# Causal attention block followed by top-2 mixture-of-experts feed-forward with shared expert

A Trainium2 kernel in Tile, and a series of changes to it. Each change is traced through the code, then its result is given.

The kernel keeps the residual stream in `xacc`, normalizes it in four groups of 512 tokens and runs eight head pairs of rotary causal attention with operands split into high and low parts for TensorE. Each group is then normalized again and routed to two of eight experts, and indirect DMAs scatter its rows into the DRAM tile `self.xs`, where each expert owns a region of `STR` rows that starts at its index times `STR`. The expert loop loads 128-row tiles of `self.xs` at row numbers held in registers, runs the gated feed-forward in five staggered stages and scatters the weighted results into `self.y`. Tables built from the routing counts name the tiles: table `a` 17 of the tiles already full after three groups, table `b` the rest. Tile orders everything by tracked accesses and slot releases, except where the code declares that an instruction does not depend on a named group.

## The inputs

The reference program's inputs, by name, type and shape:

~~~text
L0_attn_x: float32 [8, 256, 256]
L0_attn_wq: float32 [256, 16, 128]
L0_attn_wk: float32 [256, 16, 128]
L0_attn_wv: float32 [256, 16, 128]
L0_attn_wo: float32 [16, 128, 256]
L0_ffn_gate_w: float32 [8, 256]
L0_ffn_w1: float32 [8, 256, 176]
L0_ffn_w3: float32 [8, 256, 176]
L0_ffn_w2: float32 [8, 176, 256]
L0_ffn_sw1: float32 [256, 352]
L0_ffn_sw3: float32 [256, 352]
L0_ffn_sw2: float32 [352, 256]
~~~

## The kernel

This version passes the check below.

~~~python
import math
from contextlib import ExitStack, nullcontext
import concourse.bass as bass
import concourse.tile as tile
from concourse import mybir
from concourse.masks import make_identity
from concourse._compat import with_exitstack
F16 = mybir.dt.float16
F32 = mybir.dt.float32
FR = mybir.dt.float32r
BF = mybir.dt.bfloat16
I32 = mybir.dt.int32
U32 = mybir.dt.uint32
AF = mybir.ActivationFunctionType
ALU = mybir.AluOpType
PSUM = bass.MemoryType.PSUM
P = 128
D = 256
ROW = D + 4
B = 8
S = 256
NH = 16
NT = B * S
NBLK = NT // P
NPAIR = NH // 2
EPS = 1e-5
QS = 32.0
VS = 32.0
PS_ = 1024.0
OS = 32.0
WS = 1024.0
NEG = -1e30
class Attn:
    def __init__(self, ctx, tc, x, wpk, rope):
        nc = self.nc = tc.nc
        self.tc = tc
        self.x, self.wpk = x, wpk
        cp = self.cp = ctx.enter_context(tc.tile_pool(name="cp", bufs=1))
        self.sm = ctx.enter_context(tc.tile_pool(name="sm", bufs=2))
        self.wq = ctx.enter_context(tc.tile_pool(name="wq", bufs=2, side="right"))
        self.pj = tc.alloc_tile_pool(name="pj", bufs=2, side="right", reuse_waits="tile")
        self.wk = tc.alloc_tile_pool(name="at", bufs=2, reuse_waits="tile")
        self.dp = ctx.enter_context(tc.tile_pool(name="dr", bufs=1, space=bass.MemoryType.DRAM))
        self.ps = ctx.enter_context(tc.tile_pool(name="ps", bufs=2, space=PSUM))
        self.pp = tc.alloc_tile_pool(name="pp", bufs=PJB, space=PSUM, reuse_waits="tile")
        self.xacc = cp.tile([P, NBLK, D], F32, tag="xacc", name="xacc")
        self.ident = cp.tile([P, P], F32, tag="ident", name="ident")
        make_identity(nc, self.ident)
        self.rope = self.pj.tile([P, 3, S], F32, tag="rope", name="rope", bufs=1)
        self.mask = self.wk.tile([P, 2 * P], BF, tag="mask", name="mask", bufs=1)
        nc.gpsimd.memset(self.mask, 0.0)
        nc.gpsimd.affine_select(
            out=self.mask[:, P:], in_=self.mask[:, P:], pattern=[[-1, P]], compare_op=ALU.is_ge, fill=NEG, base=0,
            channel_multiplier=1,
        )
        xv = x.rearrange("(n p) d -> p n d", p=P)
        for p in range(4):
            nc.sync.dma_start(out=self.xacc[:, 4 * p : 4 * p + 4, :], in_=xv[:, 4 * p : 4 * p + 4, :])
            if p == 0:
                self.load_w(0)
        nc.scalar.dma_start(out=self.rope, in_=rope)
        self.pow_ = cp.tile([P, 4], F32, tag="pow", name="pow_")
        nc.gpsimd.memset(self.pow_, -0.5)
        self.xT = [None] * 4
        self.proj_done = False
    def norm(self, p, rows=None):
        nc, sm = self.nc, self.sm
        mv = sm.tile([P, 4, 2], F32, tag="mv", name=f"mv{p}")
        xb = self.xacc[:, 4 * p : 4 * p + 4, :]
        for j in range(4):
            st = sm.tile([P, 6], F32, tag="st", name=f"st{p}_{j}")
            nc.vector.bn_stats(out=st, in_=xb[:, j, :])
            nc.vector.bn_aggr(out=mv[:, j, :], in_=st)
            if j % 2:
                yield
        va = sm.tile([P, 4], F32, tag="va", name=f"va{p}")
        nc.vector.tensor_scalar(va, mv[:, :, 1], EPS, None, ALU.add)
        r = sm.tile([P, 4], F32, tag="rs", name=f"rs{p}")
        nc.gpsimd.tensor_tensor(r, va, self.pow_, ALU.pow)
        t = sm.tile([P, 4], F32, tag="rt", name=f"rt{p}")
        nc.vector.tensor_tensor(t, r, va, ALU.mult)
        nc.vector.scalar_tensor_tensor(t, t, -0.5, r, ALU.mult, ALU.mult)
        nc.vector.scalar_tensor_tensor(r, t, 1.5, r, ALU.add, ALU.mult)
        if rows is None:
            xn = sm.tile([P, 4, ROW], F32, tag="xn", name=f"xn{p}", bufs=4)
        else:
            xn = rows
        yield
        for j in range(4):
            nc.vector.tensor_scalar(
                xn[:, j, 0:D], xb[:, j, :], mv[:, j, 0:1], r[:, j : j + 1], ALU.subtract, ALU.mult
            )
            if j % 2:
                yield
        xh = self.cp.tile([P, 2, 512], FR, tag="xh", name=f"xh{p}", bufs=4)
        xl = self.cp.tile([P, 2, 512], FR, tag="xl", name=f"xl{p}", bufs=4)
        for c in range(2):
            pt = self.bank(None if rows is None else p, [P, 512], f"xt{p}_{c}")
            for j in range(4):
                nc.tensor.transpose(pt[:, j * P : (j + 1) * P], xn[:, j, c * P : (c + 1) * P], self.ident)
            nc.scalar.copy(out=xh[:, c, :], in_=pt)
            nc.vector.tensor_tensor(xl[:, c, :], pt, xh[:, c, :].bitcast(F32), ALU.subtract)
            yield
        self.xT[p] = (xh, xl)
    def bank(self, p, shape, name):
        if p is None:
            return self.pp.tile(shape, F32, tag="proj", name=name)
        if p == 3:
            return self.ps.tile(shape, F32, tag="s", name=name, bufs=SB)
        if BANK == "pw":
            return self.ps.tile(shape, F32, tag="pw", name=name, bufs=PWB)
        if self.proj_done:
            return self.pp.tile(shape, F32, tag="xt", name=name, bufs=2)
        return self.pp.tile(shape, F32, tag="proj", name=name)
    def load_w(self, hp):
        nc = self.nc
        self.wst = self.pj.tile([P, 2048], F32, tag="wst", name=f"wst{hp}", bufs=1)
        nc.sync.dma_start(out=self.wst, in_=self.wpk[hp])
    def split(self, hi, lo, src, eng=None):
        nc = self.nc
        nc.scalar.copy(out=hi, in_=src)
        (eng or nc.gpsimd).tensor_tensor(lo, src, hi.bitcast(F32), ALU.subtract)
    def split_w(self, hp):
        nc = self.nc
        w = self.wq.tile([P, 2, 1536], FR, tag="w", name=f"w{hp}")
        o = self.wk.tile([P, 2, 512], F16, tag="wo", name=f"wo{hp}", bufs=WOB)
        for c in range(3):
            sl = slice(512 * c, 512 * c + 512)
            self.split(w[:, 0, sl], w[:, 1, sl], self.wst[:, sl])
        nc.scalar.activation(o[:, 0, :], self.wst[:, 1536:], AF.Copy, scale=WS)
        nc.vector.scalar_tensor_tensor(o[:, 1, :], self.wst[:, 1536:], WS, o[:, 0, :], ALU.mult, ALU.subtract)
        self.w[hp], self.o[hp] = w, o
    def proj(self, hp, p, ch):
        nc, wk, ps = self.nc, self.wk, self.ps
        xh, xl = self.xT[p]
        if ch == 0:
            self.units[hp, p] = u = {"w": self.w[hp], "o": self.o[hp]}
            u["ri"] = self.pj.tile([P, 2, 2, 2, 512], F16, tag="ri", name=f"ri{hp}_{p}", bufs=1)
        u = self.units[hp, p]
        wh, wl = u["w"][:, 0, :], u["w"][:, 1, :]
        if ch < 4:
            t, m = divmod(ch, 2)
            ri = u["ri"]
            if m == 0:
                u["xy"] = self.pj.tile([P, 4, 512], F32, tag="xy", name=f"xy{hp}_{p}_{t}", bufs=2)
            xy = u["xy"]
            pp = self.pp.tile([P, 512], F32, tag="proj", name=f"pp{hp}_{p}_{t}{m}")
            o = t * 256 + m * 128
            i = 0
            for c in range(2):
                for a, b in ((wh, xh), (wh, xl), (wl, xh)):
                    nc.tensor.matmul(
                        pp, a[:, c * 768 + o : c * 768 + o + 128], b[:, c, :], start=i == 0, stop=i == 5
                    )
                    i += 1
            def rot(eng, dst, src, tab):
                k = dst.shape[1]
                eng.tensor_tensor(
                    dst.rearrange("p a (b s) -> p a b s", b=2),
                    src.rearrange("p (a b s) -> p a b s", a=1, b=2).broadcast_to([P, k, 2, S]),
                    tab.rearrange("p a (b s) -> p a b s", b=1).broadcast_to([P, k, 2, S]),
                    ALU.mult,
                )
            if m == 0:
                rot(nc.vector, xy[:, 0:4:3, :], pp, self.rope[:, 0:2, :])
            elif OFF[t] == 0:
                rot(nc.vector, xy[:, 1:3, :], pp, self.rope[:, 0:3:2, :])
            else:
                p2 = self.pj.tile([P, 512], F32, tag="p2", name=f"p2{hp}_{p}_{t}", bufs=1)
                nc.scalar.copy(out=p2, in_=pp)
                if OFF[t] == 1:
                    rot(nc.vector, xy[:, 1:2, :], pp, self.rope[:, 0:1, :])
                    rot(nc.gpsimd, xy[:, 2:3, :], p2, self.rope[:, 2:3, :])
                else:
                    rot(nc.gpsimd, xy[:, 1:3, :], p2, self.rope[:, 0:3:2, :])
            if m == 1:
                r = self.pj.tile([P, 2, 512], F32, tag="r", name=f"r{hp}_{p}_{t}", bufs=2)
                nc.gpsimd.tensor_tensor(r, xy[:, 0:2, :], xy[:, 2:4, :], ALU.add)
                nc.scalar.copy(out=ri[:, :, t, 0, :], in_=r)
                nc.gpsimd.tensor_tensor(ri[:, :, t, 1, :], r, ri[:, :, t, 0, :], ALU.subtract)
            if ch == 3:
                u["qk"] = []
                for h in range(2):
                    d = wk.tile([P, 2, 2, 512], F16, tag="qk", name=f"qk{hp}_{p}_{h}", bufs=4)
                    for m in range(2):
                        nc.sync.dma_start(out=d[64 * m : 64 * m + 64], in_=ri[64 * h : 64 * h + 64, m])
                    u["qk"].append(d)
            return
        g = ch - 4
        if g == 0:
            u["vh"] = wk.tile([P, 4, D], F16, tag="vh", name=f"vh{hp}_{p}")
            u["vl"] = wk.tile([P, 4, D], F16, tag="vl", name=f"vl{hp}_{p}")
        vh, vl = u["vh"], u["vl"]
        pv = self.pp.tile([P, 2, D], F32, tag="proj", name=f"pv{hp}_{p}_{g}")
        for j in range(2):
            tb = 2 * g + j
            i = 0
            for c in range(2):
                for a, b in ((xh, wh), (xh, wl), (xl, wh)):
                    nc.tensor.matmul(
                        pv[:, j, :],
                        a[:, c, tb * P : tb * P + P],
                        b[:, c * 768 + 512 : c * 768 + 768],
                        start=i == 0,
                        stop=i == 5,
                    )
                    i += 1
        nc.scalar.activation(vh[:, 2 * g : 2 * g + 2, :], pv, AF.Copy, scale=VS)
        nc.vector.scalar_tensor_tensor(
            vl[:, 2 * g : 2 * g + 2, :], pv, VS, vh[:, 2 * g : 2 * g + 2, :], ALU.mult, ALU.subtract
        )
    QB = ((0, 128), (128, 384))
    def scores(self, u, n, k):
        nc, wk, ps = self.nc, self.wk, self.ps
        sc = -1.0 / math.sqrt(128.0) / (QS * QS)
        h, b = divmod(k, 2)
        d = u["qk"][h]
        s = ps.tile([P, 384], F32, tag="s", name=f"s{n}", bufs=SB)
        o = b * S
        for q, (lo, hi) in enumerate(self.QB):
            for i, (x, y) in enumerate(((0, 0), (0, 1), (1, 0))):
                nc.tensor.matmul(
                    s[:, lo:hi],
                    d[:, 0, x, o + q * P : o + q * P + P],
                    d[:, 1, y, o : o + hi - lo],
                    start=i == 0,
                    stop=i == 2,
                )
        l = wk.tile([P, 384], F32, tag="l", name=f"l{n}", bufs=LB)
        mx = wk.tile([P, 2], F32, tag="mx", name=f"mx{n}", bufs=4)
        sm = wk.tile([P, 2], F32, tag="sm", name=f"sm{n}", bufs=4)
        rs = wk.tile([P, 2], F32, tag="rc", name=f"rc{n}", bufs=4)
        for q, (lo, hi) in enumerate(self.QB):
            nc.vector.tensor_tensor_reduce(
                l[:, lo:hi], s[:, lo:hi], self.mask[:, 256 - (hi - lo) :], sc, 3e38, ALU.add, ALU.min,
                mx[:, q : q + 1],
            )
        for q, (lo, hi) in enumerate(self.QB):
            nc.scalar.activation(
                l[:, lo:hi], l[:, lo:hi], AF.Exp, bias=mx[:, q : q + 1], scale=-1.0,
                accum_out=sm[:, q : q + 1],
            )
        nc.vector.reciprocal(rs, sm)
        nc.vector.tensor_scalar(rs, rs, PS_, None, ALU.mult)
        t = wk.tile([P, 2, 384], F16, tag="t", name=f"t{n}", bufs=TB)
        for q, (lo, hi) in enumerate(self.QB):
            r = rs[:, q : q + 1]
            nc.scalar.activation(t[:, 0, lo:hi], l[:, lo:hi], AF.Copy, scale=r)
            nc.vector.scalar_tensor_tensor(t[:, 1, lo:hi], l[:, lo:hi], r, t[:, 0, lo:hi], ALU.mult, ALU.subtract)
        tt = wk.tile([P, 2, 384], F16, tag="tt", name=f"tt{n}", bufs=TTB)
        nc.sync.dma_start_transpose(
            out=tt.rearrange("p a (b q) -> p (a b) q", b=3), in_=t.rearrange("p a k -> p (a k)")
        )
        u["t", k] = tt[:, 0, :], tt[:, 1, :]
    def values(self, u, n, k):
        nc, wk, ps = self.nc, self.wk, self.ps
        h, b = divmod(k, 2)
        if b == 0:
            u["po"] = ps.tile([P, 2, S], F32, tag="po", name=f"po{n}", bufs=POB)
        if k == 0:
            u["oh"] = wk.tile([P, 2, 512], F16, tag="oh", name=f"oh{n}", bufs=OHB)
            u["ol"] = wk.tile([P, 2, 512], F16, tag="ol", name=f"ol{n}", bufs=OHB)
        po, (th, tl), vh, vl = u["po"], u["t", k], u["vh"], u["vl"]
        hs = slice(h * P, h * P + P)
        i = 0
        blk = ((0, 0, 256, 0), (1, 256, 384, 128))
        for x, y, bl in ((vh, th, blk), (vl, th, blk), (vh, tl, blk)):
            for kb, lo, hi, q in bl:
                nc.tensor.matmul(
                    po[:, b, q:256], x[:, 2 * b + kb, hs], y[:, lo:hi], start=i == 0, stop=i == 5,
                )
                i += 1
        if b == 1:
            pf = po.rearrange("p b s -> p (b s)")
            oh, ol = u["oh"][:, h, :], u["ol"][:, h, :]
            nc.scalar.activation(oh, pf, AF.Copy, scale=OS / (VS * PS_))
            nc.vector.scalar_tensor_tensor(ol, pf, OS / (VS * PS_), oh, ALU.mult, ALU.subtract)
    def outproj(self, us, n, p, g):
        nc, ps = self.nc, self.ps
        pw = ps.tile([P, 2, D], F32, tag="pw", name=f"pw{n}{g}", bufs=PWB)
        for j in range(2):
            tb = 2 * g + j
            ops = [
                (a[:, h, tb * P : tb * P + P], u["o"][:, w, h * 256 : h * 256 + 256])
                for u in us
                for a, w in ((u["oh"], 0), (u["oh"], 1), (u["ol"], 0))
                for h in range(2)
            ]
            for i, (a, b) in enumerate(ops):
                nc.tensor.matmul(pw[:, j, :], a, b, start=i == 0, stop=i == len(ops) - 1)
        xs = self.xacc[:, 4 * p + 2 * g : 4 * p + 2 * g + 2, :]
        nc.vector.scalar_tensor_tensor(xs, pw, 1.0 / (OS * WS), xs, ALU.mult, ALU.add)
    def run(self):
        self.units = {}
        self.w, self.o = {}, {}
        uk = [(hp, p) for hq in range(0, NPAIR, 2) for p in range(4) for hp in (hq, hq + 1)]
        chunks = [(i, c) for i in range(len(uk)) for c in range(6)]
        ci = 0
        def nextchunk():
            nonlocal ci
            if ci >= len(chunks):
                return
            i, c = chunks[ci]
            hp, p = uk[i]
            ci += 1
            if c == 0:
                if p == 0:
                    self.split_w(hp)
                    if hp + 1 < NPAIR:
                        self.load_w(hp + 1)
                if i + 1 == len(uk):
                    self.last_unit()
                if hp == 0:
                    list(self.norm(p))
            self.proj(hp, p, c)
            if ci == len(chunks):
                self.pj.release()
                self.pp.release()
                self.proj_done = True
                self.after_proj()
        for _ in range(LEAD):
            nextchunk()
        def stage(i, name, k):
            if not 0 <= i < len(uk):
                return
            hp, p = uk[i]
            u = self.units[hp, p]
            n = f"{hp}_{p}_{k}"
            if name == "A":
                self.scores(u, n, k)
            elif name == "C":
                self.values(u, n, k)
            else:
                j, i = i, i - 1 + i % 2
                if i > 0:
                    if j == i if i >= len(uk) - EARLY else j - i == k:
                        us = [self.units[uk[i - 1]], self.units[uk[i]]]
                        self.outproj(us, n, uk[i][1], k)
        slots = SLOTS
        todo, bg = [], 0
        for i in range(len(uk) + 1):
            for sl in slots:
                for d, name, k in sl:
                    if i + d < len(uk):
                        stage(i + d, name, k)
                nextchunk()
                bg += BG
                while bg >= 1:
                    bg -= 1
                    with self.tc.high_priority(offset=HP):
                        if todo and next(todo[0], self) is self:
                            todo.pop(0)
            for n in range(len(uk) - 8, len(uk) - 2):
                if n % 2 and i == n + (1 if n >= len(uk) - EARLY else 2):
                    todo.append(self.second(uk[n][1]))
        self.wk.release()
        with self.tc.high_priority(offset=HP):
            for g in todo:
                list(g)
    def last_unit(self):
        pass
    def after_proj(self):
        pass
    def second(self, p):
        yield
def _slots(text):
    return [[(-w.count("-"), w[0], int(w[1])) for w in sl.split()] for sl in text.split("|")]
SLOTS = _slots("C1- A0|C2- A1|C3- A2|A3|W0- C0|W1-")
LEAD = 10
BG = .5
EARLY = 8
HP, HP3 = 500, 1000
WOB, OHB = 4, 3
SAB = 1
FPOOL = 1, 4
BANK = "proj"
TAIL = 0
XB = 17
LB, TB, TTB = 3, 2, 4
POB, PWB, PJB, SB = 1, 1, 4, 2
OFF = 1, 0
E = 8
FF = 176
FH = 88
STR = NT + P
PADROW = E * STR
NTILE = 39
NFULL = 17
NCST = 2 * E + E * E + NBLK + NTILE
BIG = 1 << 20
class Block(Attn):
    def __init__(self, ctx, tc, x, wpk, rope, cst, gT, w13, w2, sw13, sw2, out):
        super().__init__(ctx, tc, x, wpk, rope)
        nc, cp = self.nc, self.cp
        self.gT, self.w13, self.w2, self.sw13, self.sw2, self.out = gT, w13, w2, sw13, sw2, out
        dp = self.dp
        self.xs = dp.tile([PADROW + P, ROW], F32, tag="xs", name="xs")
        self.y = dp.tile([NT, 2, D], F32, tag="y", name="y")
        self.cst = cp.tile([P, NCST], F32, tag="cst", name="cst")
        nc.scalar.dma_start(out=self.cst, in_=cst)
        self.ones = cp.tile([P, P], F16, tag="ones", name="ones")
        nc.gpsimd.memset(self.ones, 1.0)
        self.tri = cp.tile([P, P], F16, tag="tri", name="tri")
        nc.gpsimd.affine_select(
            out=self.tri, in_=self.ones, pattern=[[1, P]], compare_op=ALU.is_gt, fill=0.0, base=0, channel_multiplier=-1
        )
        c = 2 * E + E * E
        self.c_e, self.c_row, self.c_tri = self.cst[:, 0:E], self.cst[:, E : 2 * E], self.cst[:, 2 * E : c]
        self.c_tok, self.c_tile = self.cst[:, c : c + NBLK], self.cst[:, c + NBLK :]
        pad = self.pj.tile([P, ROW], F32, tag="r", name="pad", padded_shape=[P, 1024])
        nc.gpsimd.memset(pad, 0.0)
        nc.gpsimd.memset(pad[:, D : D + 1], float(BIG))
        self.pad = dp.tile([P, ROW], F32, tag="padd", name="padd")
        nc.scalar.dma_start(out=self.pad, in_=pad)
        nc.scalar.dma_start(out=self.xs[PADROW : PADROW + P], in_=pad)
        self.carry = cp.tile([P, 1, E], F16, tag="carry", name="carry")
        nc.vector.tensor_scalar(self.carry[:, 0, :], self.c_row, 1.0 / P, None, ALU.mult)
        gst = cp.tile([P, 2, E], F32, tag="gst", name="gst")
        nc.scalar.dma_start(out=gst, in_=gT)
        self.g = cp.tile([P, 2, 2, E], FR, tag="g", name="g")
        self.split(self.g[:, :, 0, :], self.g[:, :, 1, :], gst)
        self.rows = [None] * 4
        self.pe_ins, self.sp_ins, self.regs = [], [], [None, None]
        self.tabs = []
    def last_unit(self):
        nc = self.nc
        s13 = self.wq.tile([P, 2, 2, 4 * FF], FR, tag="w", name="s13", padded_shape=[P, 2, 2, 768])
        self.s13h, self.s13l = s13[:, 0], s13[:, 1]
        st = self.pj.tile([P, 2, 4 * FF], F32, tag="wst", name="st13", bufs=1, padded_shape=[P, 2, 1024])
        nc.sync.dma_start(out=st, in_=self.sw13)
        self.split(self.s13h, self.s13l, st)
    def after_proj(self):
        tc = self.tc
        self.mw = tc.alloc_tile_pool(name="mw", bufs=2, side="right", reuse_waits="tile")
        self.pp = tc.alloc_tile_pool(name="mp", bufs=2, space=PSUM, reuse_waits="tile")
    def wide_weights(self):
        nc, mw = self.nc, self.mw
        s2 = self.wq.tile([P, 2, 3, 512], FR, tag="w", name="s2")
        self.s2h, self.s2l = s2[:, 0, :, 0:D], s2[:, 1, :, 0:D]
        ah, al = [[s2[:, x, c, D:] for c in range(3)] for x in range(2)]
        a0 = mw.tile([P, 2, 256], FR, tag="sa0", name="sa0", bufs=1)
        self.sa = (ah, al), ([a0[:, 0]] + ah[1:], [a0[:, 1]] + al[1:])
        for c, n in ((0, P), (1, P), (2, 96)):
            st = mw.tile([n, D], F32, tag="st", name=f"st2{c}", bufs=3, padded_shape=[P, 2 * FF])
            nc.sync.dma_start(out=st, in_=self.sw2[c * P : c * P + n])
            self.split(self.s2h[:n, c, :], self.s2l[:n, c, :], st)
        self.w13h = mw.tile([P, 2, E, 2 * FF], FR, tag="w13h", name="w13h", bufs=1)
        self.w13l = mw.tile([P, 2, E, 2 * FF], FR, tag="w13l", name="w13l", bufs=1)
        for e in range(E):
            for c in range(2):
                st = mw.tile([P, 2 * FF], F32, tag="st", name=f"st{e}{c}", bufs=3)
                nc.sync.dma_start(out=st, in_=self.w13[e, :, c, :])
                self.split(self.w13h[:, c, e, :], self.w13l[:, c, e, :], st)
    def second(self, p):
        rows = self.rows[p] = self.sm.tile([P, 4, ROW], F32, tag="xn", name=f"rows{p}", bufs=4)
        self.nc.gpsimd.tensor_copy(rows[:, :, D], self.c_tok[:, 4 * p : 4 * p + 4])
        yield from self.norm(p, rows)
        yield from self.route(p)
    def scatter(self, p, si):
        nc, tc = self.nc, self.tc
        for k in range(2):
            for j in range(4):
                ins = nc.gpsimd.indirect_dma_start(
                    out=self.xs,
                    out_offset=bass.IndirectOffsetOnAxis(ap=si[:, 4 * k + j : 4 * k + j + 1], axis=0),
                    in_=self.rows[p][:, j, :],
                    in_offset=None,
                )
                self.disjoint(ins.ins, p)
                if j % 2:
                    yield
    def disjoint(self, ins, p):
        self.tc.declare_no_dep(ins, group="rows", reason="disjoint rows")
        if p == 3:
            self.tc.declare_no_dep(ins, group="full", reason="full tiles of the earlier groups")
        self.tc.add_to_no_dep_group("rows", ins)
    def fills(self, pc):
        nc, tc, sm = self.nc, self.tc, self.sm
        i0 = sm.tile([1, E], I32, tag="i0", name="i0", bufs=1)
        nc.vector.tensor_copy(i0, pc[0:1, :])
        for e in range(E):
            if e % 4 == 0:
                rows = nc.values_load_multi_w_load_instructions(
                    i0[0:1, e : e + 4], engines=[nc.sync.engine], min_val=0, max_val=(E - 1) * STR + NT,
                    skip_runtime_bounds_check_because="an expert has at most NT rows",
                )[1]
            ins = nc.sync.dma_start(out=self.xs[bass.ds(rows[e % 4], P), :], in_=self.pad)
            self.disjoint(ins.ins, 3)
    def route(self, p):
        nc, sm, ps = self.nc, self.sm, self.ps
        xh, xl = self.xT[p]
        pg = self.bank(p, [P, 4, 2, E], f"pg{p}")
        for j in range(4):
            i = 0
            for c in range(2):
                for a in (xh, xl):
                    nc.tensor.matmul(
                        pg[:, j], a[:, c, j * P : (j + 1) * P], self.g[:, c], start=i == 0, stop=i == 3
                    )
                    i += 1
        lg = sm.tile([P, 4, E], F32, tag="lg", name=f"lg{p}")
        nc.vector.tensor_reduce(lg, pg.rearrange("p j h e -> p j e h"), mybir.AxisListType.X, ALU.add)
        yield
        mx = sm.tile([P, 4, E], F32, tag="gmx", name=f"gmx{p}")
        ix = sm.tile([P, 4, E], U32, tag="gix", name=f"gix{p}")
        for j in range(4):
            nc.vector.max(out=mx[:, j, :], in_=lg[:, j, :])
            nc.vector.max_index(out=ix[:, j, :], in_max=mx[:, j, :], in_values=lg[:, j, :])
        oh = sm.tile([P, 2, 4, E], F16, tag="goh", name=f"goh{p}")
        nc.vector.tensor_tensor(
            oh,
            ix[:, :, 0:2].rearrange("p j (k o) -> p k j o", o=1).broadcast_to([P, 2, 4, E]),
            self.c_e.rearrange("p (k j e) -> p k j e", k=1, j=1).broadcast_to([P, 2, 4, E]),
            ALU.is_equal,
        )
        yield
        pr = self.bank(p, [P, 1, 4, E], f"pr{p}")
        nc.tensor.matmul(pr[:, 0], self.ones, self.carry.broadcast_to([P, 4, E]), start=True, stop=False)
        for k in range(2):
            nc.tensor.matmul(pr[:, 0], self.tri, oh[:, k], start=False, stop=False)
            for j in range(1, 4):
                nc.tensor.matmul(
                    pr[:, 0, j:, :], self.ones, oh[:, k, 0 : 4 - j, :], start=False, stop=k == 1 and j == 3
                )
        th = sm.tile([P, 4, 1], F32, tag="gth", name=f"gth{p}")
        nc.vector.tensor_tensor(th, mx[:, :, 0:1], mx[:, :, 1:2], ALU.subtract)
        nc.scalar.activation(th, th, AF.Tanh, scale=0.5)
        yield
        so = sm.tile([P, 2, 4, E], F32, tag="gso", name=f"gso{p}")
        nc.vector.tensor_tensor(so, oh, pr.broadcast_to([P, 2, 4, E]), ALU.mult)
        si = sm.tile([P, 8], U32, tag="gsi", name=f"gsi{p}", bufs=4)
        sf = sm.tile([P, 8], F32, tag="gsf", name=f"gsf{p}")
        nc.vector.tensor_reduce(sf, so.rearrange("p k j e -> p (k j) e"), mybir.AxisListType.X, ALU.add)
        nc.vector.tensor_copy(si, sf)
        rows = self.rows[p]
        nc.vector.tensor_copy(rows[:, :, D + 1 : D + 2], ix[:, :, 0:1])
        nc.vector.tensor_scalar(rows[:, :, D + 2 : D + 3], th, 0.5, 0.5, ALU.mult, ALU.add)
        nc.vector.tensor_scalar(rows[:, :, D + 3 : ROW], th, -1.0, None, ALU.mult)
        cs = sm.tile([P, 4, E], F16, tag="gcs", name=f"gcs{p}")
        nc.vector.tensor_tensor(cs, oh[:, 0], oh[:, 1], ALU.add)
        nc.vector.tensor_tensor(cs[:, 0:2], cs[:, 0:2], cs[:, 2:4], ALU.add)
        nc.vector.tensor_tensor(self.carry, self.carry, cs[:, 0:1], ALU.add)
        nc.vector.tensor_tensor(self.carry, self.carry, cs[:, 1:2], ALU.add)
        yield
        yield from self.scatter(p, si)
    def counts(self, name):
        pc = self.ps.tile([P, E], F32, tag="s", name=name, bufs=SB)
        self.nc.tensor.matmul(pc, self.ones, self.carry[:, 0, :], start=True, stop=True)
        return pc
    def spread(self, name, n, nt, w, tiles):
        nc, mx = self.nc, self.mx
        cu = mx.tile([P, E, E], F32, tag="cu", name="cu" + name, bufs=1)
        nc.vector.tensor_tensor(
            cu, nt.broadcast_to([P, E, E]), self.c_tri.rearrange("p (a b) -> p a b", a=E), ALU.mult
        )
        ce = mx.tile([P, 1, E], F32, tag="ce", name="ce" + name, bufs=1)
        nc.vector.tensor_reduce(ce[:, 0, :], cu, mybir.AxisListType.X, ALU.add)
        ge = mx.tile([P, 2, n, E], F32, tag="ge", name="ge" + name, bufs=1)
        nc.vector.tensor_tensor(
            ge[:, 0], ce.broadcast_to([P, n, E]),
            tiles.rearrange("p (j o) -> p j o", o=1).broadcast_to([P, n, E]), ALU.is_le,
        )
        nc.vector.tensor_tensor(ge[:, 1], ge[:, 0], w.broadcast_to([P, n, E]), ALU.mult)
        te = mx.tile([P, 2, n], F32, tag="te" + name, name="te" + name, bufs=1)
        nc.vector.tensor_reduce(te, ge, mybir.AxisListType.X, ALU.add)
        return ce, te
    def table(self, name, n, te, first):
        nc, mx, cp = self.nc, self.mx, self.cp
        t = mx.tile([1, 3, n], F32, tag="tr", name="tr" + name, bufs=1)
        nc.vector.tensor_tensor(t[:, 2, :], first, te[0:1, 1, :], ALU.subtract)
        nc.vector.tensor_scalar(t[:, 2, :], t[:, 2, :], float(P), None, ALU.mult)
        nc.vector.scalar_tensor_tensor(t[:, 0, :], te[0:1, 0, :], float(STR), t[:, 2, :], ALU.mult, ALU.add)
        nc.vector.tensor_scalar(t[:, 0, :], t[:, 0, :], float(PADROW), None, ALU.min)
        nc.vector.tensor_scalar(t[:, 1, :], te[0:1, 0, :], float(E - 1), None, ALU.min)
        tab = cp.tile([1, 2, n], I32, tag="tab" + name, name="tab" + name)
        nc.vector.tensor_copy(tab, t[:, 0:2, :])
        self.tabs.append((tab, te[:, 0, :], n))
    def tables_full(self):
        nc, mx = self.nc, self.mx
        pc = self.counts("pca")
        i1 = mx.tile([P, E], I32, tag="i1", name="i1a", bufs=1)
        nf = mx.tile([P, 1, E], F32, tag="nf", name="nf", bufs=1)
        nc.vector.tensor_tensor(i1, pc, self.c_row, ALU.subtract)
        nc.vector.tensor_single_scalar(i1, i1, 7, op=ALU.logical_shift_right)
        nc.vector.tensor_copy(nf[:, 0, :], i1)
        tiles = self.c_tile[:, 0:NFULL]
        ce, te = self.spread("a", NFULL, nf, nf, tiles)
        self.table("a", NFULL, te, tiles[0:1])
        a = self.na = mx.tile([P, E + 1], F32, tag="na", name="na", bufs=1)
        nc.vector.memset(a[:, E:], 0.0)
        nc.vector.tensor_tensor(a[:, 0:E], nf[:, 0, :], ce[:, 0, :], ALU.subtract)
        nc.vector.tensor_scalar(a[:, 0:E], a[:, 0:E], float(NFULL), 0.0, ALU.add, ALU.max)
        nc.vector.tensor_tensor(a[:, 0:E], a[:, 0:E], nf[:, 0, :], ALU.min)
    def tables_rest(self):
        nc, mx = self.nc, self.mx
        pc = self.counts("pcb")
        self.fills(pc)
        i1 = mx.tile([P, E], I32, tag="i1", name="i1b", bufs=1)
        nt = mx.tile([P, 2, 1, E], F32, tag="nt", name="nt", bufs=1)
        nc.vector.scalar_tensor_tensor(i1, pc, 127.0, self.c_row, ALU.add, ALU.subtract)
        nc.vector.tensor_single_scalar(i1, i1, 7, op=ALU.logical_shift_right)
        nc.vector.tensor_copy(nt[:, 1, 0, :], i1)
        a, n = self.na, NTILE - NFULL
        nc.vector.tensor_tensor(nt[:, 0, 0, :], nt[:, 1, 0, :], a[:, 0:E], ALU.subtract)
        nc.vector.tensor_tensor(nt[:, 1, 0, :], nt[:, 1, 0, :], a[:, 1:], ALU.subtract)
        _, te = self.spread("b", n, nt[:, 0], nt[:, 1], self.c_tile[:, 0:n])
        first = mx.tile([1, n], F32, tag="fi", name="fi", bufs=1)
        nc.vector.tensor_scalar(first, self.c_tile[0:1, 0:n], a[0:1, 0:1], None, ALU.add)
        self.table("b", n, te, first)
    def entry(self, eng, kind, i, seq, back):
        b = i >= NFULL
        tab, _, n = self.tabs[b]
        j = i - NFULL * b
        if j % 4 == 0:
            with self.behind(seq, i - back):
                self.regs[kind] = self.nc.values_load_multi_w_load_instructions(
                    tab[:, kind, j : min(j + 4, n)],
                    engines=[eng],
                    min_val=0,
                    max_val=(PADROW, E - 1)[kind],
                    skip_runtime_bounds_check_because="the table is clamped to these bounds",
                )[1]
        return self.regs[kind][j % 4]
    def behind(self, seq, i):
        return self.tc.issue_after(seq[i]) if i >= 0 else nullcontext()
    def expert_weights(self):
        nc, mx = self.nc, self.mx
        self.w2h = mx.tile([FH, 2, E, D], FR, tag="w2h", name="w2h", bufs=1)
        self.w2l = mx.tile([FH, 2, E, D], FR, tag="w2l", name="w2l", bufs=1)
        for e in range(E):
            for c in range(2):
                st = self.mw.tile([FH, D], F32, tag="st", name=f"stb{e}{c}", bufs=3, padded_shape=[P, 2 * FF])
                nc.sync.dma_start(out=st, in_=self.w2[e, :, c, :])
                self.split(self.w2h[:, c, e, :], self.w2l[:, c, e, :], st)
    def expert(self, i, stage):
        nc, mx, ps = self.nc, self.mx, self.ps
        if stage == 0:
            self.tile[i] = u = {}
            x = u["x"] = mx.tile([P, ROW], F32, tag="x", name=f"x{i}", bufs=XB)
            row = self.entry(nc.sync.engine, 0, i, self.sp_ins, 3)
            ins = nc.sync.dma_start(out=x, in_=self.xs[bass.ds(row, P), :]).ins
            self.sp_ins.append(ins)
            if i < NFULL:
                self.tc.add_to_no_dep_group("full", ins)
            return
        u = self.tile[i]
        x = u["x"]
        if stage == 1:
            xt = self.pp.tile([P, 2, P], F32, tag="xt", name=f"ext{i}")
            for c in range(2):
                nc.tensor.transpose(xt[:, c, :], x[:, c * P : (c + 1) * P], self.ident)
            xh = u["xh"] = mx.tile([P, 2, P], FR, tag="xh", name=f"exh{i}", bufs=2)
            xl = u["xl"] = mx.tile([P, 2, P], FR, tag="xl", name=f"exl{i}", bufs=2)
            nc.scalar.copy(out=xh, in_=xt)
            nc.vector.tensor_tensor(xl, xt, xh.bitcast(F32), ALU.subtract)
            b = i >= NFULL
            te = self.tabs[b][1][:, i - NFULL * b : i - NFULL * b + 1]
            u["id"] = mx.tile([P, 1], U32, tag="id", name=f"id{i}", bufs=8)
            nc.vector.scalar_tensor_tensor(
                u["id"], x[:, D + 1 : D + 2], te, x[:, D : D + 1], ALU.not_equal, ALU.add
            )
            w = u["w"] = mx.tile([P, 1], F32, tag="wt", name=f"wt{i}", bufs=8)
            nc.vector.scalar_tensor_tensor(
                w, x[:, D + 1 : D + 2], te, x[:, D + 3 : ROW], ALU.not_equal, ALU.mult
            )
            nc.vector.tensor_tensor(w, w, x[:, D + 2 : D + 3], ALU.add)
        elif stage == 2:
            xh, xl = u["xh"], u["xl"]
            u["e"] = self.entry(nc.tensor.engine, 1, i, self.pe_ins, 3)
            hg = ps.tile([P, 2 * FF], F32, tag="s", name=f"hg{i}", bufs=SB)
            k = 0
            for a, b in ((xh, self.w13h), (xh, self.w13l), (xl, self.w13h)):
                for c in range(2):
                    w = b[:, c].rearrange("p e f -> p (e f)")
                    ins = nc.tensor.matmul(hg, a[:, c, :], w[:, bass.ds(u["e"] * (2 * FF), 2 * FF)], start=k == 0, stop=k == 5)
                    k += 1
            self.pe_ins.append(ins.ins)
            si = u["si"] = mx.tile([P, FF], F32, tag="si", name=f"si{i}", bufs=2)
            nc.scalar.activation(si, hg[:, 0:FF], AF.Silu)
            nc.vector.tensor_tensor(si, si, hg[:, FF:], ALU.mult)
        elif stage == 3:
            at = ps.tile([FH, 2, P], F32, tag="po", name=f"eat{i}", bufs=1)
            for c in range(2):
                nc.tensor.transpose(at[:, c, :], u["si"][:, c * FH : (c + 1) * FH], self.ident)
            ah = u["ah"] = mx.tile([FH, 2, P], FR, tag="ah", name=f"eah{i}", bufs=2)
            al = u["al"] = mx.tile([FH, 2, P], FR, tag="al", name=f"eal{i}", bufs=2)
            nc.scalar.copy(out=ah, in_=at)
            nc.vector.tensor_tensor(al, at, ah.bitcast(F32), ALU.subtract)
        else:
            ah, al = u["ah"], u["al"]
            py = ps.tile([P, D], F32, tag="pw", name=f"py{i}", bufs=1)
            k = 0
            for a, b in ((ah, self.w2h), (ah, self.w2l), (al, self.w2h)):
                for c in range(2):
                    w = b[:, c].rearrange("p e f -> p (e f)")
                    nc.tensor.matmul(py, a[:, c, :], w[:, bass.ds(u["e"] * D, D)], start=k == 0, stop=k == 5)
                    k += 1
            yo = mx.tile([P, D], F32, tag="yo", name=f"yo{i}", bufs=2)
            nc.scalar.activation(yo, py, AF.Copy, scale=u["w"])
            ins = nc.gpsimd.indirect_dma_start(
                out=self.y.rearrange("t k d -> (t k) d"),
                out_offset=bass.IndirectOffsetOnAxis(ap=u["id"], axis=0),
                in_=yo,
                in_offset=None,
                bounds_check=2 * NT - 1,
                oob_is_err=False,
            )
            self.tc.declare_no_dep(ins.ins, group="y", reason="disjoint rows")
            self.tc.add_to_no_dep_group("y", ins.ins)
    def shared(self, u, m):
        nc, mw, ps = self.nc, self.mw, self.ps
        p, g = divmod(u, 2)
        xh, xl = self.xT[p]
        ah, al = self.sa[u % 2]
        if m < 3:
            o, n = ((0, P), (P, P), (2 * P, 96))[m]
            q = self.pp.tile([P, 2, 256], F32, tag="sh", name=f"sp{p}{g}_{m}")
            for t in range(2):
                i = 0
                for c in range(2):
                    for a, b in ((self.s13h, xh), (self.s13h, xl), (self.s13l, xh)):
                        nc.tensor.matmul(
                            q[:n, t, :],
                            a[:, c, t * 2 * FF + o : t * 2 * FF + o + n],
                            b[:, c, 256 * g : 256 * g + 256],
                            start=i == 0,
                            stop=i == 5,
                        )
                        i += 1
            a = mw.tile([P, 256], F32, tag="sa", name=f"sa{p}{g}_{m}", bufs=SAB)
            nc.scalar.activation(a[:n], q[:n, 0, :], AF.Silu)
            nc.vector.tensor_tensor(a[:n], a[:n], q[:n, 1, :], ALU.mult)
            nc.scalar.copy(out=ah[m][:n], in_=a[:n])
            nc.vector.tensor_tensor(al[m][:n], a[:n], ah[m][:n].bitcast(F32), ALU.subtract)
            return
        po = self.pp.tile([P, 2, D], F32, tag="sh", name=f"sy{p}{g}")
        for j in range(2):
            i = 0
            for a, b in ((ah, self.s2h), (ah, self.s2l), (al, self.s2h)):
                for m, n in ((0, P), (1, P), (2, 96)):
                    nc.tensor.matmul(
                        po[:, j, :], a[m][:n, j * P : j * P + P], b[:n, m, :], start=i == 0, stop=i == 8
                    )
                    i += 1
        xs = self.xacc[:, 4 * p + 2 * g : 4 * p + 2 * g + 2, :]
        nc.vector.tensor_tensor(xs, po, xs, ALU.add)
    def finish(self):
        nc, mx = self.nc, self.mx
        ov = self.out.rearrange("(n p) d -> p n d", p=P)
        yv = self.y.rearrange("(n p) k d -> p n (k d)", p=P)
        for p in range(4):
            o = self.xacc[:, 4 * p : 4 * p + 4, :]
            for h in range(2):
                yt = self.sm.tile([P, 2, 2 * D], F32, tag="xn", name=f"yt{p}_{h}", bufs=4, padded_shape=[P, 2, 2 * ROW])
                nc.sync.dma_start(out=yt, in_=yv[:, 4 * p + 2 * h : 4 * p + 2 * h + 2, :])
                x = o[:, 2 * h : 2 * h + 2, :]
                eng = nc.gpsimd if 2 * p + h in FPOOL else nc.vector
                for k in range(2):
                    eng.tensor_tensor(x, x, yt[:, :, k * D : k * D + D], ALU.add)
            nc.scalar.dma_start(out=ov[:, 4 * p : 4 * p + 4, :], in_=o)
    def build(self):
        tc = self.tc
        self.run()
        self.mx = tc.alloc_tile_pool(name="mx", bufs=2, reuse_waits="tile")
        with tc.high_priority(offset=HP3):
            self.tables_full()
        self.tile = {}
        for i in range(NFULL):
            self.expert(i, 0)
        with tc.high_priority(offset=HP3):
            list(self.second(3))
            self.tables_rest()
        self.wide_weights()
        self.expert_weights()
        for r in range(NTILE + 6):
            for st, lag in ((2, 4), (0, 0), (3, 5), (1, 2), (4, 6)):
                if (0 if st else NFULL) <= r - lag < NTILE:
                    self.expert(r - lag, st)
        for u in range(9):
            with tc.issue_after(self.pe_ins[-1]) if u >= 8 - TAIL else nullcontext():
                if u < 8:
                    self.shared(u, 0)
                if u:
                    self.shared(u - 1, 3)
                if u < 8:
                    self.shared(u, 1)
                    self.shared(u, 2)
        self.finish()
        self.mx.release()
        self.mw.release()
        self.pp.release()
@with_exitstack
def block_kernel(ctx: ExitStack, tc: tile.TileContext, *aps):
    Block(ctx, tc, *aps).build()
def layouts(x, wq, wk, wv, wo, gate_w, w1, w3, w2, sw1, sw3, sw2):
    import numpy as np
    x = np.ascontiguousarray(x.reshape(NT, D))
    def qk(w):
        return w.reshape(D, NPAIR, 2, 64, 2).transpose(1, 0, 4, 2, 3).reshape(NPAIR, D, 256)
    wvp = wv.reshape(D, NPAIR, 256).transpose(1, 0, 2)
    pk = np.concatenate([qk(wq), qk(wk), wvp], axis=2)
    pk = pk.reshape(NPAIR, 2, P, 768).transpose(0, 2, 1, 3).reshape(NPAIR, P, 1536)
    wop = wo.reshape(NPAIR, 2, P, D).transpose(0, 2, 1, 3).reshape(NPAIR, P, 512)
    wpk = np.ascontiguousarray(np.concatenate([pk, wop], axis=2))
    half = np.arange(64, dtype=np.float32)
    ts = np.power(np.float32(10000.0), np.float32(2.0) * half / np.float32(128)).astype(np.float32)
    ang = (np.arange(S, dtype=np.float32)[None, :] / ts[:, None]).astype(np.float32)
    c, s = np.cos(ang) * np.float32(QS), np.sin(ang) * np.float32(QS)
    rope = np.stack([c, s, -s], axis=1)
    rope = np.ascontiguousarray(np.concatenate([rope, rope], axis=0).astype(np.float32))
    tok = 2 * np.arange(NT).reshape(NBLK, P).T
    row = [np.arange(E), np.arange(E) * STR, np.tril(np.ones((E, E))).ravel(), None, np.arange(NTILE)]
    cst = np.concatenate([tok if v is None else np.tile(v, (P, 1)) for v in row], axis=1).astype(np.float32)
    def halves(w):
        return np.swapaxes(w.reshape(*w.shape[:-2], 2, -1, w.shape[-1]), -3, -2)
    gT = np.ascontiguousarray(halves(gate_w.T))
    w13 = np.ascontiguousarray(halves(np.concatenate([w1, w3], axis=2)))
    w2p = np.ascontiguousarray(halves(w2))
    sw13 = np.ascontiguousarray(halves(np.concatenate([sw1, sw3], axis=1)))
    return dict(
        x=x, wpk=wpk, rope=rope, cst=cst, gT=gT, w13=w13, w2=w2p, sw13=sw13, sw2=np.ascontiguousarray(sw2)
    )
_INS = [
    "L0_attn_x", "L0_attn_wq", "L0_attn_wk", "L0_attn_wv", "L0_attn_wo", "L0_ffn_gate_w",
    "L0_ffn_w1", "L0_ffn_w3", "L0_ffn_w2", "L0_ffn_sw1", "L0_ffn_sw3", "L0_ffn_sw2",
]
def kernel(**inputs):
    import numpy as np
    import concourse.bacc as bacc
    from concourse.bass_utils import run_bass_kernel_spmd
    arrays = layouts(*[np.asarray(inputs[n]) for n in _INS])
    nc = bacc.Bacc("TRN2", target_bir_lowering=False, num_devices=1)
    args = [
        nc.dram_tensor(n, a.shape, mybir.dt.from_np(a.dtype), kind="ExternalInput").ap() for n, a in arrays.items()
    ]
    args.append(nc.dram_tensor("out", (NT, D), F32, kind="ExternalOutput").ap())
    with tile.TileContext(nc, schedule_with_timeline_sim=True) as tc:
        block_kernel(tc, *args)
    r = run_bass_kernel_spmd(nc, [arrays], core_ids=[0])
    return r.results[0]["out"].reshape(B, S, D)
~~~

## The check

Each version is built for the chip and then run in the instruction-level simulator with its race detector on. The run must end, and the outputs must be finite and agree with the reference within bounds. A version can fail by a data race (a PSUM bank conflict among them), a semaphore race, a deadlock, NaN or inf, wrong values, a read of memory that it has not written, or a refusal by the build. The simulator fills memory that was never written with NaN and refuses most reads of bytes that still belong to an earlier tile. Tile gives a tile its slot at its first write; tiles of one tag take their slots in the order in which the code first writes them, while other ready work may be reordered; a deadlock over slots is found when the kernel is built.

## Change 1, to the kernel above

~~~diff
--- before.py
+++ after.py
@@ -695,7 +695,7 @@
                     w = b[:, c].rearrange("p e f -> p (e f)")
                     nc.tensor.matmul(py, a[:, c, :], w[:, bass.ds(u["e"] * D, D)], start=k == 0, stop=k == 5)
                     k += 1
-            yo = mx.tile([P, D], F32, tag="yo", name=f"yo{i}", bufs=2)
+            yo = mx.tile([P, D], F32, tag="yo", name=f"yo{i}", bufs=3)
             nc.scalar.activation(yo, py, AF.Copy, scale=u["w"])
             ins = nc.gpsimd.indirect_dma_start(
                 out=self.y.rearrange("t k d -> (t k) d"),
~~~

The change raises the `yo` tag in the `mx` pool, which holds each expert tile's scaled output, from two slots to three. Two things are to be checked: whether every `yo` slot is rewritten only after the indirect DMA into `self.y` has read it, and whether the `mx` pool with the third slot fits in SBUF beside the other live pools.

`nc.scalar.activation(yo, py, AF.Copy, scale=u["w"])` writes a slot and the indirect DMA reads it as `in_=yo`. That DMA drops its edges to group `y` alone, whose members are output DMAs; the activation is in no group. A slot is released after every access of its tile, so with three slots the activation of tile i waits for the DMA of tile i - 3. This place holds.

`mx` is allocated after `at` and `pj` are released, beside `cp`, `sm`, `wq` and `mw`. Padded to 32 B per partition, these take 51,328, 18,912, 24,576 and 52,352 B, together 147,168. The Trainium skill's SBUF page gives 224 KiB less 16 KiB of DMA scratch, 212,992 B, which leaves at most 65,824.

In `mx`, `w2h` and `w2l` take 32,768 B, 17 `x` slots of 1,056 B take 17,952, the `xh`, `xl`, `ah` and `al` pairs 8,192, `si` 1,408, `id` and `wt` 512, the table tags 2,624 and `yo` 3,072. The sum is 66,528 B, at least 704 too many, so `mx` cannot be placed.

Verdict: the build refuses it.

Result: the version was refused by the build.

~~~text
ValueError: Not enough space for pool "mx" with 64.96875 kb per partition, max_allocated=0 in MemoryType.SB. There was 64.125 kb per partition left
  Pool allocated at kernel.py:764
  line 838, in kernel: block_kernel(tc, *args)
~~~

## Change 2, to the kernel above

~~~diff
--- before.py
+++ after.py
@@ -375,7 +375,7 @@
 FPOOL = 1, 4
 BANK = "proj"
 TAIL = 0
-XB = 17
+XB = 12
 LB, TB, TTB = 3, 2, 4
 POB, PWB, PJB, SB = 1, 1, 4, 2
 OFF = 1, 0
@@ -470,10 +470,9 @@
                 if j % 2:
                     yield
     def disjoint(self, ins, p):
-        self.tc.declare_no_dep(ins, group="rows", reason="disjoint rows")
-        if p == 3:
-            self.tc.declare_no_dep(ins, group="full", reason="full tiles of the earlier groups")
-        self.tc.add_to_no_dep_group("rows", ins)
+        for g in ("rows", "rows3")[: 1 + (p == 3)]:
+            self.tc.declare_no_dep(ins, group=g, reason="disjoint rows")
+        self.tc.add_to_no_dep_group(g, ins)
     def fills(self, pc):
         nc, tc, sm = self.nc, self.tc, self.sm
         i0 = sm.tile([1, E], I32, tag="i0", name="i0", bufs=1)
@@ -695,7 +694,7 @@
                     w = b[:, c].rearrange("p e f -> p (e f)")
                     nc.tensor.matmul(py, a[:, c, :], w[:, bass.ds(u["e"] * D, D)], start=k == 0, stop=k == 5)
                     k += 1
-            yo = mx.tile([P, D], F32, tag="yo", name=f"yo{i}", bufs=2)
+            yo = mx.tile([P, D], F32, tag="yo", name=f"yo{i}", bufs=3)
             nc.scalar.activation(yo, py, AF.Copy, scale=u["w"])
             ins = nc.gpsimd.indirect_dma_start(
                 out=self.y.rearrange("t k d -> (t k) d"),
@@ -764,17 +763,14 @@
         self.mx = tc.alloc_tile_pool(name="mx", bufs=2, reuse_waits="tile")
         with tc.high_priority(offset=HP3):
             self.tables_full()
-        self.tile = {}
-        for i in range(NFULL):
-            self.expert(i, 0)
-        with tc.high_priority(offset=HP3):
             list(self.second(3))
             self.tables_rest()
         self.wide_weights()
         self.expert_weights()
+        self.tile = {}
         for r in range(NTILE + 6):
             for st, lag in ((2, 4), (0, 0), (3, 5), (1, 2), (4, 6)):
-                if (0 if st else NFULL) <= r - lag < NTILE:
+                if 0 <= r - lag < NTILE:
                     self.expert(r - lag, st)
         for u in range(9):
             with tc.issue_after(self.pe_ins[-1]) if u >= 8 - TAIL else nullcontext():
~~~

The change moves the full-tile loads into the main expert loop, cuts `XB` to 12, gives `yo` three slots, and puts group 3's scatters and the fills in `rows3`. Two things are to be checked: whether every load from `self.xs` waits for all scatters and fills that write its rows, and whether 12 `x` slots serve the loop without a circular wait.

Each group emits 2 × 4 = 8 scatters. For `p` below 3 the slice keeps `"rows"` alone, so 24 scatters join `rows`; for `p` of 3 the loop ends with `g` at `"rows3"`, which takes group 3's 8 scatters and the 8 fills. Their rows differ: scatters take successive positions from `carry`, and a fill starts at the final count. Every load is now traced after `list(self.second(3))` and `self.tables_rest()` and declares no exemption; `disjoint` declares only against `rows` and `rows3`, so joining `full` frees nothing. Read-after-write edges hold each load behind all 32 scatters and 8 fills.

Tile i is loaded at r = i, and its `x` is read only by stage 1 at r = i + 2; later stages use `xh`, `xl`, `id` and `wt`. Three `x` are open at once in code order. Load i takes the slot of tile i - 12, whose last reader is traced at r = i - 10, so the wait points backwards and no circle forms. `mx` sheds five `x` slots of 1,056 B and gains one `yo` of 1,024, so it shrinks.

Verdict: it passes the check.

Result: the version passed the check.

## Change 3, on top of change 2

~~~diff
--- before.py
+++ after.py
@@ -375,7 +375,7 @@
 FPOOL = 1, 4
 BANK = "proj"
 TAIL = 0
-XB = 12
+XB = 17
 LB, TB, TTB = 3, 2, 4
 POB, PWB, PJB, SB = 1, 1, 4, 2
 OFF = 1, 0
@@ -640,7 +640,7 @@
             ins = nc.sync.dma_start(out=x, in_=self.xs[bass.ds(row, P), :]).ins
             self.sp_ins.append(ins)
             if i < NFULL:
-                self.tc.add_to_no_dep_group("full", ins)
+                self.tc.declare_no_dep(ins, group="rows3", reason="full tiles of the earlier groups")
             return
         u = self.tile[i]
         x = u["x"]
~~~

The change sets `XB` back to 17 and makes full-tile loads declare no dependence on `rows3` instead of joining `full`. Two things are to be checked: whether 17 `x` slots and three `yo` slots fit in SBUF with the rest of `mx`, and whether the rows that table `a` names for those loads are never written by a `rows3` member.

`XB = 17` gives `x` 17 slots of 260 fp32, 1,040 B padded to 1,056, so 17,952 B per partition; three `yo` slots take 3,072. With `w2h` and `w2l` at 32,768, the `xh`, `xl`, `ah` and `al` pairs at 8,192, `si` 1,408, `id` and `wt` 512 and the table tags 2,624, `mx` asks for 66,528 B. Live beside it are `cp` 51,328, `sm` 18,912, `wq` 24,576 and `mw` 52,352, together 147,168. The Trainium skill's SBUF page leaves 208 KiB, 212,992 B, after the DMA scratch. At most 65,824 B remain, at least 704 too few, so `mx` cannot be placed.

Table `a` comes from `self.counts("pca")`, traced before `second(3)`, and names tiles that lie wholly below an expert's count after groups 0 to 2. Group 3's scatters start at that count and the fills at the final one, so `rows3` members never write those rows. The declaration names `rows3` alone, so it exempts no scatter of groups 0 to 2; the refusal comes from the pool's size, which is checked before any run.

Verdict: the build refuses it.

Result: the version was refused by the build.

~~~text
ValueError: Not enough space for pool "mx" with 64.96875 kb per partition, max_allocated=0 in MemoryType.SB. There was 64.125 kb per partition left
  Pool allocated at kernel.py:763
  line 834, in kernel: block_kernel(tc, *args)
~~~

## Change 4, on top of change 2

~~~diff
--- before.py
+++ after.py
@@ -640,7 +640,7 @@
             ins = nc.sync.dma_start(out=x, in_=self.xs[bass.ds(row, P), :]).ins
             self.sp_ins.append(ins)
             if i < NFULL:
-                self.tc.add_to_no_dep_group("full", ins)
+                self.tc.declare_no_dep(ins, group="rows3", reason="full tiles of the earlier groups")
             return
         u = self.tile[i]
         x = u["x"]
@@ -763,6 +763,10 @@
         self.mx = tc.alloc_tile_pool(name="mx", bufs=2, reuse_waits="tile")
         with tc.high_priority(offset=HP3):
             self.tables_full()
+        self.tile = {}
+        for i in range(NFULL):
+            self.expert(i, 0)
+        with tc.high_priority(offset=HP3):
             list(self.second(3))
             self.tables_rest()
         self.wide_weights()
~~~

The change adds a pass of `NFULL` stage-0 loads before `second(3)`, keeps the main loop's own, and makes full-tile loads declare no dependence on `rows3`. Two things are to be checked: whether 17 early loads over 12 `x` slots, with group 3's scatters traced after them, leave no circular wait, and whether stage 1 of each tile reads an `x` holding that tile's finished rows.

The early pass traces 17 loads over 12 slots. Before the main loop `self.tile = {}` drops each early entry, so an early `x` has no reader and its slot frees when its DMA lands. Early loads 12 to 16 thus wait for early loads 0 to 4, and all 17 wait for table `a` and the 24 scatters of groups 0 to 2, traced before them. Group 3's scatters exempt `rows` and `rows3`, which hold no load, so they wait for the early loads; no early load waits for group 3. No circle closes.

Stage 1 at r = i + 2 reads the `x` that the main loop loaded at r = i. Main load i is load 17 + i of the tag and takes the slot of load 5 + i, so for i up to 11 it follows an early load that itself waited for groups 0 to 2; tiles 12 to 16 follow main tiles 0 to 4. Table `a` rows lie below each expert's count after those groups, and `rows3` writes start at it or above. Tiles 17 to 38 declare nothing and wait for every writer.

Verdict: it passes the check.

Result: the version passed the check.
